# A change to a kernel

A Trainium2 kernel in raw Bass. Each change is traced through the code before it is run; then its result is given, and at the end why.

## The inputs

The reference program's inputs, by name, type and shape:

~~~text
L0_attn_a_x: float32 [2, 1024, 128]
L0_attn_a_Wq_w: float32 [128, 128]
L0_attn_a_Wq_b: float32 [128]
L0_attn_a_Wk_w: float32 [128, 128]
L0_attn_a_Wk_b: float32 [128]
L0_attn_a_Wv_w: float32 [128, 128]
L0_attn_a_Wv_b: float32 [128]
L0_attn_a_Wo_w: float32 [128, 128]
L0_attn_a_Wo_b: float32 [128]
L0_attn_b_norm_weight: float32 [128]
L0_attn_b_w_q: float32 [128, 128]
L0_attn_b_w_k: float32 [128, 128]
L0_attn_b_w_v: float32 [128, 128]
L0_attn_b_w_f: float32 [128, 128]
L0_attn_b_gnorm_weight: float32 [128]
L0_attn_b_w_o: float32 [128, 128]
L0_ffn_Wqkv: float32 [6, 128, 3072]
L0_ffn_q_scale: float32 [6, 64]
L0_ffn_k_scale: float32 [6, 64]
L0_ffn_Wo: float32 [6, 1024, 128]
L0_ffn_ln_g: float32 [6, 128]
L0_ffn_ln_b: float32 [6, 128]
L0_ffn_W1: float32 [6, 128, 682]
L0_ffn_b1: float32 [6, 682]
L0_ffn_W2: float32 [6, 341, 128]
L0_ffn_b2: float32 [6, 128]
~~~

## The kernel

This version passes the check below. Parts that the changes do not touch are left out, as marked.

~~~python
from contextlib import ExitStack
import concourse.bass as bass
from concourse import mybir
F32 = mybir.dt.float32
BF16 = mybir.dt.bfloat16
F32R = mybir.dt.float32r
ALU = mybir.AluOpType
ACT = mybir.ActivationFunctionType
AX = mybir.AxisListType
P = 128
B, T, D = 2, 1024, 128
N = B * T
CH = 512
NC = N // CH
LN_EPS = 1e-5
HA = 16
QB = T // P
DEPTH, HEADS, DH, WIN = 6, 16, 64, 32
INNER = HEADS * DH
PAIRS = HEADS // 2
BLK = 64
NB = CH // BLK
KEYS = BLK + WIN
QK_SCALE = 8.0
FI = int(D * 4 * 2 / 3)
FT = -(-FI // P)
FR = FI - (FT - 1) * P
HG, DG = 4, 32
KK = P // DG
KG = DG // KK
NEG = -1e30
SS_SCALE = 2.0 ** 16
SS_EPS = 1e-24 * SS_SCALE
SS_BACK = 8 * 0.6931471805599453
ONE = 1
def pipelined(eng, per, count, lag, slot, peel_last=False):
    def run(it, first=False, end=False):
        for j in range(lag if end else per):
            def unit(k, j=j):
                back, jj = divmod(j - k, per)
                if (first and back < 0) or (end and back >= 0):
                    return None
                return it + back, jj
            slot(j, unit)
    assert lag <= per
    run(0, first=True)
    with eng.Fori(1, count - 1 if peel_last else count) as it:
        run(it)
    if peel_last:
        run(count - 1)
    run(count, end=True)
def hybrid_kernel(nc, w, c, out):
    ctx = ExitStack()
    scope = [ctx]
    def sb(name, shape, dt=F32):
        return scope[0].enter_context(nc.sbuf_tensor(name, shape, dt))
    def sem(name):
        return ctx.enter_context(nc.semaphore(name))
    with ctx:
        bank = [ctx.enter_context(nc.psum_tensor(f"bank{i}", [P, CH], F32)) for i in range(4)]
        wide = [ctx.enter_context(nc.psum_tensor(f"wide{i}", [P, 2 * CH], F32)) for i in range(2)]
# ... lines 62 to 74 left out
        def cs(k):
            return slice(k * CH, (k + 1) * CH)
# ... lines 77 to 109 left out
        eps_set = sem("eps_set")
        with ExitStack() as inner:
            scope[0] = inner
            xtok = sb("xtok", [P, N // P, D])
            with nc.Block() as block:
                @block.sync
                def _(sp):
                    for n, (dst, src) in enumerate(((ident[:, :], c["ident"]), (identb[:, :], c["identb"]),
                                                    (jmean[:, :], c["jmean"]))):
                        sp.dma_start(dst, src).then_inc(const_ld, 16)
                    sp.dma_start(xtok[:, :, :], w["L0_attn_a_x"].rearrange("b (n p) d -> p (b n) d", p=P))\
                        .then_inc(x_ld, 16)
                @block.tensor
                def _(pe):
                    pe.wait_ge(const_ld, 48)
                    pe.wait_ge(x_ld, 16)
                    for k in range(NC):
                        for i in range(4):
                            m = pe.transpose(bank[k][:, i * P:(i + 1) * P], xtok[:, 4 * k + i, :], ident[:, :])
                        m.then_inc(tin_mm, 1)
                @block.scalar
                def _(act):
                    for k in range(NC):
                        act.wait_ge(tin_mm, k + 1)
                        act.activation(xT[:, cs(k)], bank[k][:, :], ACT.Copy).then_inc(tin_cp, 1)
                @block.vector
                def _(dve):
                    dve.memset(ln_eps[:, :], LN_EPS).then_inc(eps_set, 1)
                    dve.memset(ss_eps[:, :], SS_EPS).then_inc(eps_set, 1)
                    dve.memset(ss_back[:, :], SS_BACK).then_inc(eps_set, 1)
            scope[0] = ctx
        stage_a(nc, w, c, sem, bank, wide, xT, y, ident, identb, ln_pe, ln_act, ln_dve, cs, 0)
        S = stack_semaphores(sem)
# ... lines 143 to 147 left out
        out_mm, out_cp, out_st = sem("out_mm"), sem("out_cp"), sem("out_st")
        with ExitStack() as inner:
            scope[0] = inner
            otok = sb("otok", [P, N // P, D])
            with nc.Block() as block:
                @block.tensor
                def _(pe):
                    for k in range(NC):
                        for i in range(4):
                            m = pe.transpose(bank[k][:, i * P:(i + 1) * P],
                                             xT[:, (4 * k + i) * P:(4 * k + i + 1) * P], ident[:, :])
                        m.then_inc(out_mm, 1)
                @block.scalar
                def _(act):
                    for k in range(NC):
                        act.wait_ge(out_mm, k + 1)
                        act.activation(otok[:, 4 * k:4 * k + 4, :],
                                       bank[k][:, :].rearrange("p (i d) -> p i d", i=4), ACT.Copy).then_inc(out_cp, 1)
                @block.sync
                def _(sp):
                    ov = out.rearrange("b (n p) d -> p (b n) d", p=P)
                    for k in range(NC):
                        sp.wait_ge(out_cp, k + 1)
                        sp.dma_start(ov[:, 4 * k:4 * k + 4, :], otok[:, 4 * k:4 * k + 4, :]).then_inc(out_st, 16)
                    sp.wait_ge(out_st, 16 * NC)
            scope[0] = ctx
def stage_a(nc, w, c, sem, bank, wide, xT, y, ident, identb, ln_pe, ln_act, ln_dve, cs, ln_call):
    with ExitStack() as st:
        def sb(name, shape, dt=F32):
            return st.enter_context(nc.sbuf_tensor(name, shape, dt))
# ... lines 178 to 199 left out
        def hT(k):
            return y[:, cs(k)]
        with nc.Block() as block:
            @block.sync
            def _(sp):
                for i, nm in enumerate("qkvo"):
                    sp.dma_start(wtok[:, i, :], w[f"L0_attn_a_W{nm}_w"]).then_inc(a_ld, 16)
                    sp.dma_start(bias[:, i:i + 1], w[f"L0_attn_a_W{nm}_b"].rearrange("(p a) -> p a", a=1))\
                        .then_inc(a_ld, 16)
                for dst, src in ((hmask[:, :], c["a_hmask"]), (cmask[:, :, :], c["a_cmask"]), (dmask[:, :], c["a_dmask"])):
                    sp.dma_start(dst, src).then_inc(a_ld, 16)
            @block.tensor
            def _(pe):
                ln_pe(pe, ln_call, lambda k: xT[:, cs(k)])
                pe.wait_ge(a_ld, 16 * 11)
                pe.wait_ge(norm_done, 1)
                for i in range(4):
                    m = pe.transpose(bank[0][:, i * P:(i + 1) * P], wtok[:, i, :], ident[:, :])
                m.then_inc(wt_mm, 1)
                pe.wait_ge(wt_cp, 1)
                for k in range(NC):
                    for i in range(3):
                        n = 3 * k + i
                        o = bank[1 + n % 6] if n % 6 > 2 else bank[1 + n % 6][:, :]
                        if n >= 6:
                            pe.wait_ge(pr_cp, n - 5)
                        if i < 2:
                            m = pe.matmul(o, wT[:, i, :], hT(k), start=True, stop=True)
                        else:
                            for t in range(4):
                                m = pe.matmul(o[:, t * P:(t + 1) * P], y[:, (4 * k + t) * P:(4 * k + t + 1) * P],
                                              wT[:, 2, :], start=(t == 0), stop=(t == 3), skip_group_check=True)
                        m.then_inc(pr_mm, 1)
            @block.scalar
            def _(act):
                ln_act(act, ln_call)
                act.wait_ge(wt_mm, 1)
                act.activation(wT[:, :, :], bank[0][:, :].rearrange("p (i d) -> p i d", i=4), ACT.Copy).then_inc(wt_cp, 1)
                for n in range(3 * NC):
                    k, i = divmod(n, 3)
                    src = bank[1 + n % 6] if n % 6 > 2 else bank[1 + n % 6][:, :]
                    act.wait_ge(pr_mm, n + 1)
                    if i < 2:
                        act.activation((qT, kT)[i][:, cs(k)], src, ACT.Identity, bias=bias[:, i:i + 1]).then_inc(pr_cp, 1)
                    else:
                        act.activation(v[:, 4 * k:4 * k + 4, :], src.rearrange("p (t d) -> p t d", t=4), ACT.Copy)\
                            .then_inc(pr_cp, 1)
            @block.vector
            def _(dve):
                dve.memset(zero[:, :], 0.0).then_inc(zero_set, 1)
                ln_dve(dve, ln_call, lambda k: xT[:, cs(k)], hT)
                dve.drain().then_inc(norm_done, 1)
        s_mm, smax_done, exp_done = sem("a_s_mm"), sem("a_smax_done"), sem("a_exp_done")
# ... lines 253 to 259 left out
        LAG = 2
        SC, PR = 2, 4
# ... lines 262 to 266 left out
        def grp(a, n, g, i):
            return n + 1 if a == 0 else 4 * g + i - 3
        with nc.Block() as block:
            @block.tensor
            def _(pe):
                for b in range(B):
                    if b:
                        pe.wait_ge(o_cp, 2 * b)
                        pe.wait_ge(res_done, 2 * b)
                    for a in range(2):
                        pe.matmul(oacc[a][:, :], zero[:, 0:P], zero[:, :], start=True, stop=False, skip_group_check=True)
                    def slot(j, unit, b=b):
                        u = unit(0)
                        if u:
                            n, g, i = at(b, u)
                            s = scores[i % SC]
                            if i == 0:
                                pe.wait_ge(qm_done, g + 1)
                            pe.wait_ge(exp_done, n + 1)
                            for a in range((i + 4) // 4):
                                e = min(CH * (a + 1), P * (i + 1))
                                pe.matmul(s[:, CH * a:e], qm[:, i * P:(i + 1) * P], kT[:, b * T + CH * a:b * T + e],
                                          start=True, stop=False, skip_group_check=True)
                            pe.matmul(s[:, i * P:(i + 1) * P], identb[:, :], dmask[:, :],
                                      start=False, stop=True, skip_group_check=True).then_inc(s_mm, 1)
                        u = unit(LAG)
                        if u:
                            n, g, i = at(b, u)
                            if i == 0:
                                pe.wait_ge(vm_done, g + 1)
                            pe.wait_ge(pn_done, n + 1)
                            for a in range((i + 4) // 4):
                                pe.wait_ge(pt_cp[a], grp(a, n, g, i) - 1)
                                for kb in range(4 * a, min(4 * a + 4, i + 1)):
                                    m = pe.transpose(turned[a][:, (kb % 4) * P:(kb % 4 + 1) * P],
                                                     prob[:, i % PR, kb * P:(kb + 1) * P], ident[:, :])
                                m.then_inc(t_mm[a], 1)
                            for kb in range(i + 1):
                                if kb % 4 == 0:
                                    pe.wait_ge(pt_cp[kb // 4], grp(kb // 4, n, g, i))
                                m = pe.matmul(oacc[i // 4][:, (i % 4) * P:(i % 4 + 1) * P], vm[:, kb, :],
                                              pT[:, i % 2, kb, :], start=False, stop=False, skip_group_check=True)
                            m.then_inc(pv_mm, 1)
                    pipelined(pe, QB, HA, LAG, slot)
                    for a in range(2):
                        pe.wait_ge(o_cp, 2 * b + a + 1)
                        pe.matmul(scores[0][:, a * CH:(a + 1) * CH], wT[:, 3, :], oT[:, a * CH:(a + 1) * CH],
                                  start=True, stop=True).then_inc(wo_mm, 1)
            @block.scalar
            def _(act):
                act.sem_inc(exp_done, SC)
                for b in range(B):
                    def slot(j, unit, b=b):
                        u = unit(0)
                        if u:
                            n, g, i = at(b, u)
                            act.wait_ge(smax_done, n + 1)
                            act.wait_ge(pv_mm, n + 1)
                            e = P * (i + 1)
                            act.activation(prob[:, i % PR, 0:e], scores[i % SC][:, 0:e], ACT.Exp, bias=nmax[:, i % 4:i % 4 + 1],
                                           accum_out=rsum[:, i % 4:i % 4 + 1]).then_inc(exp_done, 1)
                        u = unit(LAG)
                        if u:
                            n, g, i = at(b, u)
                            act.wait_ge(pv_mm, n + 1 + PR - 2)
                            for a in range((i + 4) // 4):
                                k = min(4, i + 1 - 4 * a)
                                act.wait_ge(t_mm[a], grp(a, n, g, i))
                                act.activation(pT[:, i % 2, 4 * a:4 * a + k, :],
                                               turned[a][:, 0:k * P].rearrange("p (k q) -> p k q", k=k), ACT.Copy)\
                                    .then_inc(pt_cp[a], 1)
                    pipelined(act, QB, HA, LAG, slot)
                    act.wait_ge(pv_mm, units * (b + 1) + PR)
                    if b:
                        act.wait_ge(wo_mm, 2 * b)
                    for a in range(2):
                        act.activation(oT[:, a * CH:(a + 1) * CH], oacc[a][:, :], ACT.Identity, bias=bias[:, 2:3])\
                            .then_inc(o_cp, 1)
            @block.gpsimd
            def _(pool):
                pool.sem_inc(pv_mm, PR)
                for b in range(B):
                    with pool.Fori(0, HA) as h:
                        pool.wait_ge(pv_mm, units * b + QB * h + PR)
                        pool.tensor_tensor(vm[:, :, :], v[:, QB * b:QB * b + QB, :],
                                           cmask[:, bass.ds(h, 1), :].broadcast_to([P, QB, D]), ALU.mult).then_inc(vm_done, 1)
            @block.vector
            def _(dve):
                for b in range(B):
                    def slot(j, unit, b=b):
                        u = unit(0)
                        if u:
                            n, g, i = at(b, u)
                            if i == 0:
                                dve.wait_ge(s_mm, n)
                                dve.tensor_scalar(qm[:, :], qT[:, b * T:(b + 1) * T], hmask[:, bass.ds(u[0], 1)], None, ALU.mult)\
                                    .then_inc(qm_done, 1)
                            dve.wait_ge(s_mm, n + 1)
                            dve.wait_ge(exp_done, n + 1)
                            dve.tensor_reduce(nmax[:, i % 4:i % 4 + 1], scores[i % SC][:, 0:P * (i + 1)], AX.X, ALU.max,
                                              negate=True).then_inc(smax_done, 1)
                        u = unit(1)
                        if u:
                            n, g, i = at(b, u)
                            dve.wait_ge(exp_done, n + 1 + SC)
                            dve.reciprocal(rinv[:, i % 4:i % 4 + 1], rsum[:, i % 4:i % 4 + 1]).then_inc(rinv_done, 1)
                            dve.wait_ge(rinv_done, n + 1)
                            dve.tensor_scalar(prob[:, i % PR, 0:P * (i + 1)], prob[:, i % PR, 0:P * (i + 1)],
                                              rinv[:, i % 4:i % 4 + 1], None, ALU.mult).then_inc(pn_done, 1)
                    pipelined(dve, QB, HA, 1, slot)
                    for a in range(2):
                        dve.wait_ge(wo_mm, 2 * b + a + 1)
                        xs = xT[:, b * T + a * CH:b * T + (a + 1) * CH]
                        dve.scalar_tensor_tensor(out=xs, in0=scores[0][:, a * CH:(a + 1) * CH], scalar=bias[:, 3:4], in1=xs,
                                                 op0=ALU.add, op1=ALU.add).then_inc(res_done, 1)
def stack_semaphores(sem):
    names = """ld const_ld zeroed wst_ld wqkv_ready wo_ready ffw_ld q_mm k_mm ssq_mm ssk_mm va_mm vs_ld
            s_mm t_mm pv_mm wo_mm sqq_done sqk_done rlq_done rlk_done rq_done rk_done va_cp exp_done
            pt_cp o_cp pq_done pk_done swap_ld addq_done addk_done qn_done kn_done smax_done ssub_done
            ssum_done rinv_done pn_done y_add y_start shift_done a_mm g_mm gelu_done h_done out_mm y_done
            bias_done x_done"""
    return {n: sem("b_" + n) for n in names.split()}
def stack(rep, ln_call, S, nc, w, c, bank, wide, xT, y, ident, identb, ln_eps, ss_eps, ss_back,
          ln_pe, ln_act, ln_dve, norm_done, cs, cen):
    with ExitStack() as st:
        def sb(name, shape, dt=F32):
            return st.enter_context(nc.sbuf_tensor(f"b{rep}_{name}", shape, dt))
        PAD = BLK
        xs = sb("xs", [P, N])
        rot = sb("rot", [P, 4, T])
        band = sb("band", [P, 2, 4 * KEYS], BF16)
        same = sb("same", [P, P])
        wst = sb("wst", [P, 4, P])
        wqkv = sb("wqkv", [P, 3, P])
        wo = sb("wo", [P, P])
        qks = sb("qks", [P, 2])
        lng = sb("lng", [P, 2])
        w1 = sb("w1", [P, 2, FT * P])
        w2 = sb("w2", [P, FT, P])
        b1 = sb("b1", [P, 2, FT])
        b2 = sb("b2", [P, 1])
        sq = sb("sq", [P, 2, CH])
        rr = sb("rr", [P, 2, 2, CH])
        prc = sb("prc", [P, 2, 2, CH])
        prs = sb("prs", [P, 2, 2, CH])
        sws = sb("sws", [P, 2, 2, CH])
        qd = sb("qd", [P, 2, NB, 2, BLK])
        kr = sb("kr", [P, PAD + T])
        va = sb("va", [P, 1 + N // P, P])
        vs = sb("vs", [P, N // P, P])
        prob = sb("prob", [P, 4, NB, P])
        smx = sb("smx", [P, 2, NB])
        ssm = sb("ssm", [P, 2, NB])
        rinv = sb("rinv", [P, 2, NB])
        pT = sb("pT", [P, 2, 4, P])
        oT = sb("oT", [P, 2, NB, BLK])
        gel = sb("gel", [P, FT, CH])
        hid = sb("hid", [P, 2, FT, CH])
        L0 = DEPTH * rep
        U0 = 32 * L0
        def um(u, l):
            return 32 * l + 4 * u[0] + u[1], u[1]
        def at_bank(i):
            return bank[i] if i >= 4 else bank[i][:, :]
        with nc.Block() as block:
            @block.sync
            def _(sp):
                for dst, src in ((rot[:, :, :], c["rot"]), (band[:, :, :], c["band"]), (same[:, :], c["same_head"])):
                    sp.dma_start(dst, src).then_inc(S["const_ld"], 16)
                with sp.Fori(L0, L0 + DEPTH) as l:
                    li = l - L0
                    def pair_weights(p, sp=sp, l=l, li=li):
                        sp.wait_ge(S["wqkv_ready"], ONE + PAIRS * l + p)
                        sp.wait_ge(S["wo_ready"], ONE + PAIRS * l + p)
                        sp.wait_ge(S["zeroed"], ONE + 9 * (rep + 1))
                        wq = w["L0_ffn_Wqkv"][li, :, :].rearrange("d (i q f) -> d i q f", i=3, f=P)
                        sp.dma_start(wst[:, 0:3, :], wq[:, :, p, :]).then_inc(S["wst_ld"], 16)
                        sp.dma_start(wst[:, 3, :], w["L0_ffn_Wo"][li, bass.ts(p, P), :]).then_inc(S["wst_ld"], 16)
                    pair_weights(0)
                    sp.wait_ge(S["y_done"], ONE + NC * l)
                    sp.wait_ge(S["zeroed"], ONE + 9 * (rep + 1))
                    for i, nm in enumerate(("L0_ffn_q_scale", "L0_ffn_k_scale")):
                        for h in range(2):
                            sp.dma_start(qks[h * DH:(h + 1) * DH, i:i + 1], w[nm][li, :].rearrange("(p a) -> p a", a=1))\
                                .then_inc(S["ld"], 16)
                    f = "L0_ffn_"
                    for a in range(2):
                        sp.dma_start(w1[:, a, 0:FI], w[f + "W1"][li, :, a * FI:(a + 1) * FI]).then_inc(S["ffw_ld"], 16)
                        for i in range(FT):
                            r = P if i < FT - 1 else FR
                            sp.dma_start(b1[0:r, a, i:i + 1], w[f + "b1"][li, a * FI + i * P:a * FI + i * P + r]
                                         .rearrange("(p a) -> p a", a=1)).then_inc(S["ffw_ld"], 16)
                    sp.dma_start(w2[:, 0:FT - 1, :], w[f + "W2"][li, 0:(FT - 1) * P, :].rearrange("(i p) d -> p i d", p=P))\
                        .then_inc(S["ffw_ld"], 16)
                    sp.dma_start(w2[0:FR, FT - 1, :], w[f + "W2"][li, (FT - 1) * P:FI, :]).then_inc(S["ffw_ld"], 16)
                    for dst, nm in ((lng[:, 0:1], "ln_g"), (lng[:, 1:2], "ln_b"), (b2[:, 0:1], "b2")):
                        sp.dma_start(dst, w[f + nm][li, :].rearrange("(p a) -> p a", a=1)).then_inc(S["ffw_ld"], 16)
                    def slot(j, unit, sp=sp, l=l):
                        u = unit(0)
                        if u:
                            U, k = um(u, l)
                            sp.wait_ge(S["pk_done"], ONE + U + 1)
                            for h in range(4):
                                o = h ^ 1
                                sp.dma_start(sws[32 * o:32 * o + 32, k % 2, :, :], prs[32 * h:32 * h + 32, k % 2, :, :])\
                                    .then_inc(S["swap_ld"], 16)
                            sp.wait_ge(S["va_cp"], ONE + U + 1)
                            sp.dma_start(vs[0:BLK, 4 * k:4 * k + 4, :], va[BLK:P, 4 * k:4 * k + 4, :]).then_inc(S["vs_ld"], 16)
                            sp.dma_start(vs[BLK:P, 4 * k:4 * k + 4, :], va[0:BLK, 4 * k + 1:4 * k + 5, :]).then_inc(S["vs_ld"], 16)
                    for j in range(4):
                        slot(j, lambda k, j=j: (0, j))
                    with sp.Fori(1, PAIRS) as p:
                        pair_weights(p)
                        for j in range(4):
                            slot(j, lambda k, j=j: (p, j))
            @block.gpsimd
            def _(pool):
                if rep == 0:
                    for s in S.values():
                        pool.sem_inc(s, ONE)
                for t in (w1[:, :, :], w2[:, :, :], b1[:, :, :], qd[:, :, :, :, :], kr[:, 0:PAD], va[:, 0, :],
                          prob[:, :, :, 0:P - KEYS]):
                    pool.memset(t, 0.0).then_inc(S["zeroed"], 1)
                pool.wait_ge(S["zeroed"], ONE + 9 * rep + 7)
                for b in range(B):
                    pool.memset(xs[BLK:P, b * T:b * T + 1], 0.0).then_inc(S["zeroed"], 1)
                with pool.Fori(L0, L0 + DEPTH) as l:
                    def slot(j, unit, pool=pool, l=l):
                        u = unit(2)
                        if u:
                            U, k = um(u, l)
                            pool.wait_ge(S["rinv_done"], ONE + U + 1)
                            pool.tensor_tensor(prob[:, k, :, P - KEYS:P], prob[:, k, :, P - KEYS:P],
                                               rinv[:, k % 2, :].rearrange("p (b a) -> p b a", a=1).broadcast_to([P, NB, KEYS]),
                                               ALU.mult).then_inc(S["pn_done"], 1)
                        u = unit(0)
                        if u:
                            U, k = um(u, l)
                            pool.wait_ge(S["swap_ld"], ONE + 64 * (U + 1))
                            for i, nm in enumerate(("addq_done", "addk_done")):
                                pool.tensor_tensor(prc[:, k % 2, i, :], prc[:, k % 2, i, :], sws[:, k % 2, i, :], ALU.add)\
                                    .then_inc(S[nm], 1)
                    pipelined(pool, 4, PAIRS, 3, slot)
            @block.tensor
            def _(pe):
                pe.wait_ge(S["const_ld"], ONE + 48 * (rep + 1))
                ln_pe(pe, ln_call, lambda k: xT[:, cs(k)])
                with pe.Fori(L0, L0 + DEPTH) as l:
                    def slot(j, unit, pe=pe, l=l):
                        a, b, d = unit(0), unit(1), unit(3)
                        if a:
                            U, k = um(a, l)
                            X = xs[:, cs(k)]
                            if j == 0:
                                pe.wait_ge(S["wqkv_ready"], ONE + PAIRS * l + a[0] + 1)
                            pe.wait_ge(S["va_cp"], ONE + U)
                            pe.matmul(bank[0][:, :], wqkv[:, 0, :], X, start=True, stop=True).then_inc(S["q_mm"], 1)
                        if d:
                            UD, kd = um(d, l)
                            turn(pe, UD, kd, 0)
                        if a:
                            pe.wait_ge(S["pk_done"], ONE + U)
                            pe.matmul(bank[1][:, :], wqkv[:, 1, :], X, start=True, stop=True).then_inc(S["k_mm"], 1)
                        if d:
                            values(pe, UD, kd, 0)
                        if a:
                            pe.wait_ge(S["sqq_done"], ONE + U + 1)
                            pe.wait_ge(S["y_add"], ONE + UD if d else 32 * l)
                            pe.matmul(bank[2][:, :], same[:, :], sq[:, 0, :], start=True, stop=True).then_inc(S["ssq_mm"], 1)
                        if d:
                            turn(pe, UD, kd, 1)
                        if b:
                            UB, kb = um(b, l)
                            first = kb % 2 == 0
                            pe.wait_ge(S["kn_done"], ONE + UB + 1)
                            pe.wait_ge(S["ssub_done"], ONE + UB)
                            for h in range(2):
                                s = wide[0][:, h * CH:h * CH + 4 * KEYS]
                                pe.matmul(s, identb[:, :], band[:, 0 if first and h == 0 else 1, :],
                                          start=True, stop=False, skip_group_check=True)
                                for i in range(4):
                                    n = 4 * h + i
                                    at = PAD + (kb % 2) * CH + n * BLK - WIN
                                    m = pe.matmul(s[:, i * KEYS:(i + 1) * KEYS], qd[:, kb % 2, n, :, :]
                                                  .rearrange("p h q -> p (h q)"), kr[:, at:at + KEYS],
                                                  start=False, stop=(i == 3), skip_group_check=True)
                            m.then_inc(S["s_mm"], 1)
                        if d:
                            values(pe, UD, kd, 1)
                        if a:
                            pe.wait_ge(S["sqk_done"], ONE + U + 1)
                            pe.wait_ge(S["rlk_done"], ONE + U)
                            pe.matmul(bank[3][:, :], same[:, :], sq[:, 1, :], start=True, stop=True).then_inc(S["ssk_mm"], 1)
                            pe.wait_ge(S["pq_done"], ONE + U + 1)
                            for t in range(4):
                                at = k * CH + t * P
                                m = pe.matmul(bank[0][:, t * P:(t + 1) * P], xs[:, at:at + P], wqkv[:, 2, :],
                                              start=(t == 0), stop=(t == 3), skip_group_check=True)
                            m.then_inc(S["va_mm"], 1)
                        if d:
                            if kd == 0:
                                pe.wait_ge(S["wo_ready"], ONE + PAIRS * l + d[0] + 1)
                            pe.wait_ge(S["o_cp"], ONE + 4 * UD + 4)
                            if a:
                                pe.wait_ge(S["rlq_done"], ONE + U + 1)
                            else:
                                pe.wait_ge(S["rlq_done"], ONE + 32 * l + 32)
                                pe.wait_ge(S["y_add"], ONE + UD)
                            pe.matmul(bank[2][:, :], wo[:, :], oT[:, kd % 2, :, :].rearrange("p b q -> p (b q)"),
                                      start=True, stop=True).then_inc(S["wo_mm"], 1)
                    def turn(pe, UD, kd, h):
                        if h == 0:
                            pe.wait_ge(S["pn_done"], ONE + UD + 1)
                        pe.wait_ge(S["pt_cp"], ONE + 2 * UD + h)
                        for i in range(4):
                            m = pe.transpose(bank[6][:, i * P:(i + 1) * P], prob[:, kd, 4 * h + i, :], ident[:, :])
                        m.then_inc(S["t_mm"], 1)
                    def values(pe, UD, kd, h):
                        pe.wait_ge(S["pt_cp"], ONE + 2 * UD + h + 1)
                        pe.wait_ge(S["o_cp"], ONE + 4 * UD + 2 * h)
                        if h == 0:
                            pe.wait_ge(S["vs_ld"], ONE + 32 * (UD + 1))
                        for i in range(4):
                            n = 4 * h + i
                            v = va[:, 1 + 4 * kd + n // 2, :] if n % 2 else vs[:, 4 * kd + n // 2, :]
                            m = pe.matmul(bank[7][:, i * P:(i + 1) * P], v, pT[:, h, i, :],
                                          start=(i == 0), stop=(i == 3), skip_group_check=True)
                        m.then_inc(S["pv_mm"], 1)
                    pe.wait_ge(S["shift_done"], ONE + 4 * l + 2)
                    pipelined(pe, 4, PAIRS, 3, slot)
                    pe.wait_ge(S["shift_done"], ONE + 4 * l + 4)
                    for name, count in (("va_cp", 32), ("pk_done", 32), ("y_add", 32), ("rlk_done", 32),
                                        ("ssub_done", 32), ("pt_cp", 64), ("o_cp", 128)):
                        pe.wait_ge(S[name], ONE + count * (l + 1))
                    ln_pe(pe, ln_call + 1 + (l - L0), lambda k: xs[:, cs(k)])
                    pe.wait_ge(S["ffw_ld"], ONE + 208 * (l + 1))
                    def up(k, pe=pe, l=l):
                        pe.wait_ge(S["bias_done"], ONE + NC * l + k + 1)
                        for i in range(FT):
                            if k:
                                pe.wait_ge(S["h_done"], ONE + FT * (NC * l + k - 1) + i + 1)
                            for a, nm in enumerate(("a_mm", "g_mm")):
                                pe.matmul(at_bank(2 * i + a), w1[:, a, i * P:(i + 1) * P], cen[:, k, :],
                                          start=True, stop=True).then_inc(S[nm], 1)
                    up(0)
                    for k in range(NC):
                        if k + 1 < NC:
                            up(k + 1)
                        pe.wait_ge(S["h_done"], ONE + FT * (NC * l + k + 1))
                        if k >= 2:
                            pe.wait_ge(S["y_done"], ONE + NC * l + k - 1)
                        for i in range(FT):
                            m = pe.matmul(bank[6 + k % 2], w2[:, i, :], hid[:, k % 2, i, :], start=(i == 0), stop=(i == FT - 1))
                        m.then_inc(S["out_mm"], 1)
            @block.scalar
            def _(act):
                ln_act(act, ln_call)
                with act.Fori(L0, L0 + DEPTH) as l:
                    act.preload_act_table_set("natural_log_exp_and_others")
                    def slot(j, unit, act=act, l=l):
                        a, b, d = unit(0), unit(1), unit(3)
                        def turned(h):
                            act.wait_ge(S["t_mm"], ONE + 2 * UD + h + 1)
                            act.activation(pT[:, h, :, :], bank[6].rearrange("p (i q) -> p i q", i=4), ACT.Copy)\
                                .then_inc(S["pt_cp"], 1)
                        def outputs(h):
                            act.wait_ge(S["pv_mm"], ONE + 2 * UD + h + 1)
                            o = bank[7].rearrange("p (i h q) -> p i h q", i=4, h=2)
                            for e in range(2):
                                act.activation(oT[e * DH:(e + 1) * DH, kd % 2, 4 * h:4 * h + 4, :],
                                               o[e * DH:(e + 1) * DH, :, e, :], ACT.Copy).then_inc(S["o_cp"], 1)
                        def inverse_norm(i, mm, ln, done):
                            act.wait_ge(S[mm], ONE + U + 1)
                            act.activation(rr[:, k % 2, i, :], bank[2 + i][:, :], ACT.Ln, bias=ss_eps[:, 0:1], scale=SS_SCALE)\
                                .then_inc(S[ln], 1)
                            act.wait_ge(S[ln], ONE + U + 1)
                            act.activation(rr[:, k % 2, i, :], rr[:, k % 2, i, :], ACT.Exp, bias=ss_back[:, 0:1], scale=-0.5)\
                                .then_inc(S[done], 1)
                        if a and j == 0:
                            g = PAIRS * l + a[0]
                            act.wait_ge(S["wst_ld"], ONE + 32 * (g + 1))
                            act.wait_ge(S["va_mm"], ONE + 4 * g)
                            act.activation(wqkv[:, :, :], wst[:, 0:3, :], ACT.Copy).then_inc(S["wqkv_ready"], 1)
                        if a and j == 3:
                            g = PAIRS * l + a[0]
                            act.wait_ge(S["wo_mm"], ONE + 4 * g)
                            act.activation(wo[:, :], wst[:, 3, :], ACT.Copy).then_inc(S["wo_ready"], 1)
                        if a:
                            U, k = um(a, l)
                            act.wait_ge(S["q_mm"], ONE + U + 1)
                            act.activation(sq[:, 0, :], bank[0][:, :], ACT.Square).then_inc(S["sqq_done"], 1)
                        if d:
                            UD, kd = um(d, l)
                            turned(0)
                        if a:
                            act.wait_ge(S["k_mm"], ONE + U + 1)
                            act.activation(sq[:, 1, :], bank[1][:, :], ACT.Square).then_inc(S["sqk_done"], 1)
                        if d:
                            outputs(0)
                        if a:
                            inverse_norm(0, "ssq_mm", "rlq_done", "rq_done")
                        if d:
                            turned(1)
                            outputs(1)
                        if b:
                            UB, kb = um(b, l)
                            act.wait_ge(S["ssub_done"], ONE + UB + 1)
                            act.activation(prob[:, kb, :, P - KEYS:P], prob[:, kb, :, P - KEYS:P], ACT.Exp, scale=QK_SCALE)\
                                .then_inc(S["exp_done"], 1)
                        if a:
                            inverse_norm(1, "ssk_mm", "rlk_done", "rk_done")
                            act.wait_ge(S["va_mm"], ONE + U + 1)
                            act.activation(va[:, 4 * k + 1:4 * k + 5, :], bank[0][:, :].rearrange("p (t d) -> p t d", t=4), ACT.Copy)\
                                .then_inc(S["va_cp"], 1)
                    pipelined(act, 4, PAIRS, 3, slot)
                    ln_act(act, ln_call + 1 + (l - L0))
                    for k in range(NC):
# ... lines 684 to 695 left out
            def _(dve):
                dve.wait_ge(S["zeroed"], ONE + 9 * (rep + 1))
                dve.wait_ge(S["const_ld"], ONE + 48 * (rep + 1))
                ln_dve(dve, ln_call, lambda k: xT[:, cs(k)], lambda k: y[:, cs(k)])
                dve.wait_ge(norm_done, NC * (ln_call + 1))
                def shift():
# ... lines 702 to 704 left out
                    dve.tensor_copy(dst[:, :, 1:T], src[:, :, 0:T - 1]).then_inc(S["shift_done"], 1)
                with dve.Fori(L0, L0 + DEPTH) as l:
                    dve.wait_ge(S["y_done"], ONE + NC * l)
                    shift()
                    dve.wait_ge(S["ld"], ONE + 64 * (l + 1))
                    def slot(j, unit, dve=dve, l=l):
                        a, b, c_, d = unit(0), unit(1), unit(2), unit(3)
                        if c_:
                            UC, kc = um(c_, l)
                            dve.wait_ge(S["exp_done"], ONE + UC + 1)
                            dve.tensor_reduce(ssm[:, kc % 2, :], prob[:, kc, :, P - KEYS:P], AX.X, ALU.add)\
                                .then_inc(S["ssum_done"], 1)
                            dve.wait_ge(S["ssum_done"], ONE + UC + 1)
                            dve.reciprocal(rinv[:, kc % 2, :], ssm[:, kc % 2, :]).then_inc(S["rinv_done"], 1)
                        if b:
                            UB, kb = um(b, l)
                            dve.wait_ge(S["addq_done"], ONE + UB + 1)
                            dve.wait_ge(S["rq_done"], ONE + UB + 1)
                            for h in range(2):
                                hs = slice(h * DH, (h + 1) * DH)
                                dve.tensor_tensor(qd[hs, kb % 2, :, h, :],
                                                  prc[hs, kb % 2, 0, :].rearrange("p (n q) -> p n q", n=NB),
                                                  rr[hs, kb % 2, 0, :].rearrange("p (n q) -> p n q", n=NB), ALU.mult)\
                                    .then_inc(S["qn_done"], 1)
                            dve.wait_ge(S["addk_done"], ONE + UB + 1)
                            dve.wait_ge(S["rk_done"], ONE + UB + 1)
                            at = PAD + (kb % 2) * CH
                            dve.tensor_tensor(kr[:, at:at + CH], prc[:, kb % 2, 1, :], rr[:, kb % 2, 1, :], ALU.mult)\
                                .then_inc(S["kn_done"], 1)
                        if a:
                            U, k = um(a, l)
                            t = slice((k % 2) * CH, (k % 2 + 1) * CH)
                            for i, sqd, done in ((0, "sqq_done", "pq_done"), (1, "sqk_done", "pk_done")):
                                dve.wait_ge(S[sqd], ONE + U + 1)
                                for o, r in ((prc, 0), (prs, 1)):
                                    m = dve.scalar_tensor_tensor(out=o[:, k % 2, i, :], in0=bank[i][:, :], scalar=qks[:, i:i + 1],
                                                                 in1=rot[:, 2 * i + r, t], op0=ALU.mult, op1=ALU.mult)
                                m.then_inc(S[done], 1)
                        if b:
                            sc = wide[0][:, :].rearrange("p (h c) -> p h c", h=2)[:, :, 0:4 * KEYS]\
                                .rearrange("p h (i k) -> p h i k", k=KEYS)
                            dve.wait_ge(S["s_mm"], ONE + UB + 1)
                            dve.tensor_reduce(smx[:, kb % 2, :], sc, AX.X, ALU.max).then_inc(S["smax_done"], 1)
                            dve.wait_ge(S["smax_done"], ONE + UB + 1)
                            dve.tensor_tensor(prob[:, kb, :, P - KEYS:P].rearrange("p (h i) k -> p h i k", h=2), sc,
                                              smx[:, kb % 2, :].rearrange("p (h i a) -> p h i a", h=2, a=1)
                                              .broadcast_to([P, 2, 4, KEYS]), ALU.subtract).then_inc(S["ssub_done"], 1)
                        if d:
                            UD, kd = um(d, l)
                            dve.wait_ge(S["wo_mm"], ONE + UD + 1)
                            dve.tensor_tensor(y[:, cs(kd)], bank[2][:, :], y[:, cs(kd)], ALU.add).then_inc(S["y_add"], 1)
                    pipelined(dve, 4, PAIRS, 3, slot)
                    dve.wait_ge(S["y_add"], ONE + 32 * (l + 1))
                    shift()
                    dve.wait_ge(S["shift_done"], ONE + 4 * l + 4)
                    dve.wait_ge(S["ffw_ld"], ONE + 208 * (l + 1))
                    ln_dve(dve, ln_call + 1 + (l - L0), lambda k: xs[:, cs(k)],
                           lambda k: cen[:, k, :], gain=lng[:, 0:1])
                    def hidden(k, dve=dve, l=l):
                        for i in range(FT):
# ... lines 765 to 781 left out
def stage_c(nc, w, c, sem, bank, wide, xT, y, ident, jmean, ln_eps, sqr, rstd, ln_pe, ln_act, ln_dve, norm_done, cs, ln_call):
    with ExitStack() as st:
        def sb(name, shape, dt=F32):
            return st.enter_context(nc.sbuf_tensor("c_" + name, shape, dt))
# ... lines 786 to 832 left out
        def rms_dve(dve, n, t):
            for k in range(NC):
                dve.wait_ge(rrs_done, NC * n + k + 1)
                dve.scalar_tensor_tensor(out=t(k), in0=t(k), scalar=gains[:, n:n + 1], in1=rstd[:, k, :],
                                         op0=ALU.mult, op1=ALU.mult).then_inc(rms_done, 1)
        with nc.Block() as block:
            @block.sync
            def _(sp):
                for i, nm in enumerate(names):
                    sp.dma_start(wtok[:, i, :], w["L0_attn_b_" + nm]).then_inc(ld, 16)
                for i, nm in enumerate(("norm_weight", "gnorm_weight")):
                    sp.dma_start(gains[:, i:i + 1], w["L0_attn_b_" + nm].rearrange("(p a) -> p a", a=1)).then_inc(ld, 16)
                for dst, nm in ((hmask[:, :], "c_hmask"), (pick[:, :, :], "c_pick"), (put[:, :, :], "c_put"),
                                (spread[:, :], "c_spread")):
                    sp.dma_start(dst, c[nm]).then_inc(ld, 16)
            @block.tensor
            def _(pe):
                ln_pe(pe, ln_call, lambda k: xT[:, cs(k)])
                rms_pe(pe, 0)
                pe.wait_ge(ld, 16 * 11)
                for i in range(5):
                    o = bank[i // 4]
                    m = pe.transpose(o[:, (i % 4) * P:(i % 4 + 1) * P], wtok[:, i, :], ident[:, :])
                m.then_inc(wt_mm, 1)
                pe.wait_ge(wt_cp, 2)
                pe.wait_ge(rms_done, NC)
                for k in range(NC):
                    for i in range(4):
                        if k:
                            pe.wait_ge(pr_cp, 4 * (k - 1) + i + 1)
                        pe.matmul(bank[i][:, :], wT[:, i, :], y[:, cs(k)], start=True, stop=True).then_inc(pr_mm, 1)
            @block.scalar
            def _(act):
                ln_act(act, ln_call)
                act.wait_ge(norm_done, NC * (ln_call + 1))
                rms_act(act, 0, lambda k: y[:, cs(k)])
                act.wait_ge(wt_mm, 1)
                act.activation(wT[:, 0:4, :], bank[0][:, :].rearrange("p (i d) -> p i d", i=4), ACT.Copy).then_inc(wt_cp, 1)
                act.activation(wT[:, 4, :], bank[1][:, 0:P], ACT.Copy).then_inc(wt_cp, 1)
                for k in range(NC):
                    for i in range(4):
                        act.wait_ge(pr_mm, 4 * k + i + 1)
                        if i < 3:
                            act.activation(qkv[:, i, cs(k)], bank[i][:, :], ACT.Silu).then_inc(pr_cp, 1)
                        else:
                            act.activation(f[:, cs(k)], bank[i][:, :], ACT.Copy).then_inc(pr_cp, 1)
                act.wait_ge(pr_cp, 4 * NC)
                act.activation(e[:, :], f[:, :], ACT.Abs).then_inc(f_step, 1)
                act.wait_ge(f_step, 1)
                act.activation(e[:, :], e[:, :], ACT.Exp, scale=-1.0).then_inc(f_step, 1)
                act.wait_ge(f_step, 2)
                act.activation(e[:, :], e[:, :], ACT.Ln, bias=1.0).then_inc(f_step, 1)
                act.wait_ge(f_step, 4)
                act.activation(e[:, :], f[:, :], ACT.Tanh, scale=-1.0 / 32).then_inc(f_step, 1)
            @block.vector
            def _(dve):
                ln_dve(dve, ln_call, lambda k: xT[:, cs(k)], lambda k: y[:, cs(k)])
                dve.wait_ge(norm_done, NC * (ln_call + 1))
                dve.wait_ge(ld, 16 * 11)
                rms_dve(dve, 0, lambda k: y[:, cs(k)])
                dve.memset(oT[:, :], 0.0)
                dve.tensor_copy(pickr[:, :, :], pick[:, :, :])
                dve.wait_ge(f_step, 3)
                dve.scalar_tensor_tensor(out=f[:, :], in0=f[:, :], scalar=0.0, in1=e[:, :], op0=ALU.min,
                                         op1=ALU.subtract).then_inc(f_step, 1)
                dve.wait_ge(f_step, 5)
                dve.tensor_scalar(f[:, :], e[:, :], 1.0, None, ALU.add).then_inc(f_step, 1)
                dve.wait_ge(f_step, 6)
                dve.reciprocal(f[:, :], f[:, :]).then_inc(f_step, 1)
                dve.wait_ge(f_step, 7)
                dve.scalar_tensor_tensor(out=s[:, :], in0=e[:, :], scalar=2.0, in1=f[:, :], op0=ALU.mult,
                                         op1=ALU.mult).then_inc(f_step, 1)
# ... lines 905 to 910 left out
        R = 2 * KG
        with nc.Block() as block:
            @block.gpsimd
            def _(pool):
                for t in (in_done, prod_done, acc_done, in_mm, scan_done):
                    pool.sem_inc(t, ONE)
                with pool.Fori(0, B) as b:
                    with pool.Fori(0, HG) as h:
                        g = b * HG + h
                        for i in range(3):
                            pool.wait_ge(hi_done, 3 * g + i + 1)
                            pool.tensor_tensor(lo[:, i, :], own[:, i, :], hi[:, i, :], ALU.subtract).then_inc(lo_done, 1)
            @block.tensor
            def _(pe):
                with pe.Fori(0, B) as b:
                    with pe.Fori(0, HG) as h:
                        g = b * HG + h
                        pe.wait_ge(own_done, 4 * g + 4)
                        pe.wait_ge(hi_done, 3 * g + 3)
                        pe.wait_ge(lo_done, 3 * g + 3)
                        pe.wait_ge(acc_done, ONE + 2 * g)
                        for a in range(2):
                            pe.matmul(bank[2 + a][:, :], spread[:, :], own[:, 3, cs(a)], start=True, stop=True).then_inc(rep_mm, 1)
                        def enter(r, pe=pe, g=g):
                            pe.wait_ge(in_done, ONE + R * g + r)
                            for a in range(2):
                                for part in (hi, lo):
                                    m = pe.matmul(bank[4 + a], pickr[:, r % KG, :], part[:, 1 if r < KG else 2, cs(a)],
                                                  start=(part is hi), stop=(part is lo))
                            m.then_inc(in_mm, 1)
                        def query(r, pe=pe, g=g):
                            pe.wait_ge(prod_done, ONE + R * g + r)
                            for a in range(2):
                                for part in (hi, lo):
                                    m = pe.matmul(bank[6 + a], pickr[:, r, :], part[:, 0, cs(a)],
                                                  start=(part is hi), stop=(part is lo))
                            m.then_inc(qb_mm, 1)
                        def gather(r, pe=pe, g=g):
                            pe.wait_ge(prod_done, ONE + R * g + r + 1)
                            for a in range(2):
                                m = pe.matmul(bank[a][:, :], spread[:, :] if r < KG else put[:, r % KG, :], prod[:, r % 2, cs(a)],
                                              start=(r % KG == 0), stop=(r % KG == KG - 1), skip_group_check=True)
                            m.then_inc(red_mm, 1)
                        enter(0)
                        query(0)
                        for r in range(KG):
                            enter(r + 1)
                            if r + 1 < KG:
                                query(r + 1)
                            gather(r)
                        pe.wait_ge(z_cp, 2 * g + 2)
                        pe.wait_ge(rep_cp, 4 * g + 4)
                        for i in range(QB):
                            m = pe.transpose(bank[2 + i // 4][:, (i % 4) * P:(i % 4 + 1) * P], zs[:, i * P:(i + 1) * P], ident[:, :])
                        m.then_inc(zt_mm, 1)
                        pe.wait_ge(p_step, 6 * g + 6)
                        for i in range(QB):
                            m = pe.transpose(bank[2 + i // 4][:, (i % 4) * P:(i % 4 + 1) * P],
                                             prr[:, i, :, :].rearrange("p k m -> p (k m)"), ident[:, :])
                        m.then_inc(pt_mm, 1)
                        for r in range(KG, R):
                            if r + 1 < R:
                                enter(r + 1)
                            gather(r)
            @block.scalar
            def _(act):
                act.sem_inc(red_mm, 2)
                with act.Fori(0, B) as b:
                    with act.Fori(0, HG) as h:
                        g = b * HG + h
                        act.wait_ge(in_mm, ONE + R * g)
                        for i in range(4):
                            src = qkv[:, i, bass.ds(b * T, T)] if i < 3 else s[:, bass.ds(b * T, T)]
                            act.activation(own[:, i, :], src, ACT.Copy, scale=hmask[:, bass.ds(h, 1)]).then_inc(own_done, 1)
                        for i in range(3):
                            act.wait_ge(own_done, 4 * g + i + 1)
                            act.activation(hi[:, i, :], own[:, i, :], ACT.Copy).then_inc(hi_done, 1)
                        act.wait_ge(scan_done, ONE + R * g)
                        for a in range(2):
                            act.wait_ge(rep_mm, 2 * g + a + 1)
                            act.activation(srep[:, cs(a)], bank[2 + a][:, :], ACT.Copy).then_inc(rep_cp, 1)
                            act.activation(lrep[:, cs(a)], bank[2 + a][:, :], ACT.Identity, bias=1.0, scale=-1.0).then_inc(rep_cp, 1)
                        act.wait_ge(red_mm, R * g + KG + 2)
                        for a in range(2):
                            act.activation(zs[:, cs(a)], bank[a][:, :], ACT.Copy).then_inc(z_cp, 1)
                        act.wait_ge(p_step, 6 * g + 2)
                        act.activation(pm[:, :, :], pm[:, :, :], ACT.Exp).then_inc(p_step, 1)
                        act.wait_ge(pt_mm, g + 1)
                        for a in range(2):
                            act.activation(prep[:, cs(a)], bank[2 + a][:, :], ACT.Copy).then_inc(prep_done, 1)
            @block.vector
            def _(dve):
                with dve.Fori(0, B) as b:
                    with dve.Fori(0, HG) as h:
                        g = b * HG + h
                        dve.wait_ge(rep_cp, 4 * g + 4)
# ... lines 1007 to 1050 left out
        sw_done, o_mm, o_add = sem("c_sw_done"), sem("c_o_mm"), sem("c_o_add")
        with nc.Block() as block:
            @block.scalar
            def _(act):
                for k in range(NC):
                    act.activation(oT[:, cs(k)], oT[:, cs(k)], ACT.Silu).then_inc(sw_done, 1)
                act.wait_ge(sw_done, NC)
                rms_act(act, 1, lambda k: oT[:, cs(k)])
            @block.tensor
            def _(pe):
                rms_pe(pe, 1)
                for k in range(NC):
                    pe.wait_ge(rms_done, NC + k + 1)
                    pe.matmul(bank[k][:, :], wT[:, 4, :], oT[:, cs(k)], start=True, stop=True).then_inc(o_mm, 1)
            @block.vector
            def _(dve):
                dve.wait_ge(sw_done, NC)
                rms_dve(dve, 1, lambda k: oT[:, cs(k)])
                for k in range(NC):
                    dve.wait_ge(o_mm, k + 1)
                    dve.tensor_tensor(xT[:, cs(k)], bank[k][:, :], xT[:, cs(k)], ALU.add).then_inc(o_add, 1)
# ... lines 1072 to 1107 left out
def kernel(**inputs):
# ... lines 1109 to 1114 left out
    for group, named in ((w, inputs), (c, constants())):
        for name, a in named.items():
            a = _np.ascontiguousarray(a)
            arrays[f"in_{name}"] = a
            group[name] = nc.dram_tensor(f"in_{name}", a.shape, _mybir.dt.from_np(a.dtype), kind="ExternalInput").ap()
    out = nc.dram_tensor("out_0", (B, T, D), _mybir.dt.float32, kind="ExternalOutput").ap()
# ... lines 1121 to 1124 left out
~~~

## The check

Each version is built for the chip and then run in the instruction-level simulator with its race detector on. The run must end, and the outputs must be finite and agree with the reference within bounds. A version can fail by a data race, a semaphore race, a deadlock, NaN or inf, wrong values, a read of memory that it has not written, or a refusal by the build. The simulator fills memory that was never written with NaN and refuses most reads of bytes that still belong to an earlier tile. The race detector takes semaphore waits and drains, with what follows from them, as order. Queue order serves between TensorE's matmuls and transposes, except in the row-tile case below; on another engine it does not order a compute instruction's write after an earlier compute instruction's read, whatever the distance. It also counts as data races, when nothing orders them, two engines on one PSUM bank and 32-partition quadrant, reads included; two matmuls from different row tiles of one tiling mode into one bank and quadrant; and two Pool instructions in which different Q7 cores both read or both write the same 16 partitions, the cores being counted from each operand's start partition. A wait on an engine's compute instruction covers its earlier compute instructions. Most reads of SBUF or PSUM bytes last written under another tensor's name are refused, padding included.

## Change 1, to the kernel above

~~~diff
--- before.py
+++ after.py
@@ -464,21 +464,22 @@
                     def slot(j, unit, sp=sp, l=l):
                         u = unit(0)
                         if u:
+                            if j == 0 and not isinstance(u[0], int):
+                                pair_weights(u[0])
                             U, k = um(u, l)
                             sp.wait_ge(S["pk_done"], ONE + U + 1)
                             for h in range(4):
                                 o = h ^ 1
                                 sp.dma_start(sws[32 * o:32 * o + 32, k % 2, :, :], prs[32 * h:32 * h + 32, k % 2, :, :])\
                                     .then_inc(S["swap_ld"], 16)
+                        u = unit(1)
+                        if u:
+                            U, k = um(u, l)
                             sp.wait_ge(S["va_cp"], ONE + U + 1)
+                            sp.wait_ge(S["vs_ld"], ONE + 32 * U)
                             sp.dma_start(vs[0:BLK, 4 * k:4 * k + 4, :], va[BLK:P, 4 * k:4 * k + 4, :]).then_inc(S["vs_ld"], 16)
                             sp.dma_start(vs[BLK:P, 4 * k:4 * k + 4, :], va[0:BLK, 4 * k + 1:4 * k + 5, :]).then_inc(S["vs_ld"], 16)
-                    for j in range(4):
-                        slot(j, lambda k, j=j: (0, j))
-                    with sp.Fori(1, PAIRS) as p:
-                        pair_weights(p)
-                        for j in range(4):
-                            slot(j, lambda k, j=j: (p, j))
+                    pipelined(sp, 4, PAIRS, 1, slot)
             @block.gpsimd
             def _(pool):
                 if rep == 0:
~~~

### Trace

1. The diff, in order.
 - Hunk line 1: in the SP `slot`, `pair_weights(u[0])` is called when `j == 0` and `u[0]` is not an int. It touches `wst`, `wst_ld`, `wqkv_ready`, `wo_ready`, `zeroed`.
 - The swap DMAs (`prs` to `sws`, `swap_ld`) stay on `unit(0)`.
 - The two `vs` DMAs (reading `va`, `vs_ld`, `va_cp`) move to `unit(1)`, one slot later.
 - New wait: `sp.wait_ge(S["vs_ld"], ONE + 32 * U)`, with U the lagged unit.
 - The hand-written peel and `Fori(1, PAIRS)` become `pipelined(sp, 4, PAIRS, 1, slot)`.

2. Loop structure. `run(0, first=True)` emits j=0..3. At j=0, `unit(1)` gives divmod(-1,4) = (-1,3), back < 0, so None. Units 0..3 swap; units 0..2 copy `vs`. In the `Fori(1, 8)` body, j=0 gives `unit(0)` = (it+0, 0) and `unit(1)` = (it-1, 3); at it=1 the lagged unit is U = 32l+3. At it=7, j=3, the lagged unit is (7,2), U = 32l+30. `run(8, end=True)` emits j=0 only: `unit(0)` has back 0, so None; `unit(1)` is (7,3), U = 32l+31. Each of 32 units swaps once and copies once, so `swap_ld` gains 64 and `vs_ld` 32 per unit, which the pool and PE waits expect.

3. Is every pair's weight load issued exactly once? The explicit `pair_weights(0)` remains above. In the peeled trip `u[0]` is 0+0, an int, so no repeat. In the loop `it + 0` comes from the loop value, as in the act code's `a[0]`, so pairs 1..7 are issued. The end trip has no `unit(0)`. `wst_ld` therefore reaches ONE+32(g+1) as `act.wait_ge(S["wst_ld"], ONE + 32 * (g + 1))` needs. The DRAM index `p` is a loop expression, like `li`, which is already an expression index.

4. Can `pair_weights(p)` overwrite `wst` early? It waits `wqkv_ready` at ONE+8l+p and `wo_ready` at ONE+8l+p, which are the completions of both ACT reads of pair p-1's `wst`. Those waits are carried inside the function, so nothing is lost by the move.

5. Deadlock through the weight load? It now stands before the `vs` copy of unit 4p-1. For p=1, `wo_ready` ONE+8l+1 needs ACT slot 3, whose copy waits `wo_mm` ONE+4·8l, previous-layer units only. For p=2, the copy in ACT slot 7 waits `wo_mm` through unit 3. That needs PE slot 6, where `values` wants `vs_ld` for UD=3. SP issues the `vs` copy of unit 3 in slot 4, and slot 8 is where it stops. There are four slots of room, and the same holds for p=7 (wants unit 23, issued in slot 24, load in slot 28).

6. Deadlock through the swap wait? In slot U, `pk_done` ONE+U+1 precedes the `vs` copy of U-1. DVE reaches that after its slot U-1, whose `d` part needs `wo_mm` of U-4, hence `vs` of U-4, issued in SP slot U-3. PE in slot U issues `turn` for U-3 before the k matmul, and `values(pe, UD, kd, 0)` after it; `turn` reads `prob`, not `vs`. ACT in slot U reaches `sqk_done` after `turned(0)`, which needs only `t_mm`. PE's `values` in slot U wants `vs` of U-3, issued in SP slot U-2. No cycle appears. At the tail PE's `d` units 29, 30, 31 find `vs` copies from slots 30, 31 and the end trip; `va_cp` for unit 31 comes from ACT slot 31, which needs only units up to 28.

7. The new wait. For U=0 it asks for ONE, given by the pool's `sem_inc` in rep 0; no `vs` DMA has been issued then, so only that increment can meet it. For U=1 it asks for 33: both copies of unit 0 whole. For U=191 it asks 6113 of `vs_ld`, all from copies already issued by this queue. Could in-flight copies mix counts? The Trainium skill's DMA page warns that two DMAs sharing one semaphore can satisfy a wait by early completions of the later one. Here copy U+1 is issued only after ONE+32(U+1) is reached, so the PE wait ONE+32(UD+1) can be met only by units 0..UD complete. The two DMAs inside a unit are always waited for together. The increments are thus better separated than before.

8. Is `va` overwritten while the later copy still reads it? Copy U reads tiles 4k..4k+3 on the high half and 4k+1..4k+4 on the low half. Tile 4k belongs to unit U-1 and is rewritten by unit U+3. Take U=1, k=1: tile 4 is written by unit 0 and next by unit 4, in ACT slot 4, after `va_mm` ONE+5. PE issues that `va_mm` in slot 4, after `values` for UD=1, which waited `vs_ld` ONE+64. So copy 1 has landed before unit 4's write. Tiles 4k+1..4k+4 are rewritten by U+4, one slot later still. The last PE wait before the next layer covers unit 31, so units 0..2 of layer l+1, which have no `d`, follow it. k=0 reads tile 0, the memset zero, behind SP's earlier `zeroed` wait.

9. Is `vs` overwritten while PE reads it? Copy U replaces what `values` of U-4 read, in PE slot U-1. It waits `va_cp` of U, which follows `va_mm` of U in PE slot U; the skill's TensorE page gives matmuls completing in program order. Closed. Old `vs` writes of the same tiles finished under the new wait.

10. Did the swap lose an implied wait? Formerly swap U+1 came after SP's wait for `va_cp` of U. `pk_done` of U+1 still implies it: q_mm of U+1 waits `va_cp` ONE+U+1. `sws` reuse: `pk_done` U follows DVE's `addq_done` and `addk_done` of U-1 in the same slot, so pool reads of U-2 and U-1 are over and `swap_ld` of U-1 is full. `prs` reuse rests on the same line.

11. Operands: the DMA slices are unchanged, with quadrant-half partition ranges as before. Static `k` from `um` is an int (u[1]), so slices stay static. No new buffer.

12. Weighing. The riskiest access is the later read of `va` tile 4k beside the rewrite by unit U+3; PE's `vs_ld` wait in `values(…, 0)`, issued before that unit's `va_mm`, closes it with no slot to spare. No printed line leads to a cycle or a count mismatch. `shift`, `ln_*` and `hidden` are left out but the change does not reach them. The forecast is a pass.

Verdict before the run: it passes the check (chance of passing: 92 in 100).

### Result

The version passed the check.

## Why change 1 passed

A near version failed with a semaphore race:

~~~text
SemaphoreRace: PE (I-2177) waits for semaphore $146 b_vs_ld >= 33, which can be met by SP (I-1750) (incremented it to 17), SP (I-1751) (incremented it to 33) and also by SP (I-1760) (incremented it to 49), SP (I-1761) (incremented it to 65): on hardware the wait may pass after either.
~~~

From that version to this one:

~~~diff
--- before.py
+++ after.py
@@ -477,4 +477,5 @@
                             U, k = um(u, l)
                             sp.wait_ge(S["va_cp"], ONE + U + 1)
+                            sp.wait_ge(S["vs_ld"], ONE + 32 * U)
                             sp.dma_start(vs[0:BLK, 4 * k:4 * k + 4, :], va[BLK:P, 4 * k:4 * k + 4, :]).then_inc(S["vs_ld"], 16)
                             sp.dma_start(vs[BLK:P, 4 * k:4 * k + 4, :], va[0:BLK, 4 * k + 1:4 * k + 5, :]).then_inc(S["vs_ld"], 16)
~~~

The place most easily broken is the count on `vs_ld`. PE waits for `ONE + 32 * (UD + 1)`, which is 33 for unit 0. Copy 0 raises the count to 17 and 33, copy 1 to 49 and 65. The near version's message names just these four increments. Its only difference is the missing `sp.wait_ge(S["vs_ld"], ONE + 32 * U)`. With it, copy 1 is issued only after copy 0 has brought the count to 33.

The kernel before had no such wait. The issue order alone does not explain what kept it from this race. Copy 0 preceded swap 1 on SP, and PE had already waited in slot 2 for `kn_done` of unit 1, which follows pool's `addk_done` and its `swap_ld` wait for unit 1. That puts copy 0's issue and, within one ring, its reads and writes before PE's slot 3 wait. The lag puts copy 0 after swap 1, so that order is lost. The wait for `kn_done` of unit 2 stands in slot 3 after `values(pe, UD, kd, 0)`, too late.

The Trainium skill's DMA page likewise gives no completion from issue order: completion is not FIFO per issuing engine, and two in flight on one semaphore can fill each other's count. The explicit wait does not rest on issue order. Nothing here was run on a chip.

The trace in hindsight. Step 7 decided it: copy U+1 is issued only after the count reaches ONE+32(U+1), so the wait for 33 can be met only by copy 0. The near version's message confirms this. Step 10 looked for an order lost by the move but considered only `va_cp`, `sws` and `prs`; it missed that swap U+1 used to follow copy U and no longer does. Step 12 ranked the `va` tile rewrite above the count; the pass shows no race reported there. The pass also settles the deadlock doubts of steps 5 and 6 for the simulated run. The left-out `shift`, `ln_*` and `hidden` were set aside as untouched by the change.

To carry over. When a DMA is moved to a later slot past another DMA on the same queue, do not take a wait on the other DMA as proof that it has completed. For each wait on its shared semaphore, check that the increments of later DMAs are ordered after that wait or after the increments that the wait counts, or that the waiting engine is already ordered after the counted increments.
